# A change to a kernel

A Trainium2 kernel in raw Bass. Each change is traced through the code before it is run; then its result is given, and at the end why.

## The inputs

From the reference program:

~~~python
kernel_name = 'mk_gps_d1_gnn_r8_17e58e'
~~~

The reference program's inputs, by name, type and shape:

~~~text
x: float32 [1250, 512]
src: int32 [21250]
dst: int32 [21250]
edge_weight: float32 [21250]
L0_gnn_Wm: float32 [512, 256]
L0_gnn_bm: float32 [256]
L0_gnn_W1: float32 [512, 128]
L0_gnn_b1: float32 [128]
L0_gnn_gamma: float32 [128]
L0_gnn_beta: float32 [128]
L0_gnn_W2: float32 [128, 512]
L0_gnn_b2: float32 [512]
L0_mix_Wq: float32 [512, 512]
L0_mix_bq: float32 [512]
L0_mix_Wk: float32 [512, 512]
L0_mix_bk: float32 [512]
L0_mix_Wv: float32 [512, 512]
L0_mix_bv: float32 [512]
L0_mix_Wp: float32 [512, 512]
L0_mix_bp: float32 [512]
L0_ffn_Ws: float32 [512, 8]
L0_ffn_bs: float32 [8]
L0_ffn_W1: float32 [8, 512, 256]
L0_ffn_b1: float32 [8, 256]
L0_ffn_W2: float32 [8, 256, 512]
L0_ffn_b2: float32 [8, 512]
~~~

## The kernel

This version passes the check below. Parts that the changes do not touch are left out, as marked.

~~~python
from contextlib import ExitStack
import math
import numpy as np
import concourse.bass as bass
import concourse.mybir as mybir
F32 = mybir.dt.float32
I32 = mybir.dt.int32
I16 = mybir.dt.int16
F16 = mybir.dt.float16
F32R = mybir.dt.float32r
ALU = mybir.AluOpType
ACT = mybir.ActivationFunctionType
X = mybir.AxisListType.X
N, D, NE = 1250, 512, 21250
TP, NT = 125, 10
KD = D // 128
H, DH = 8, 64
MD, GH = D // 2, D // 4
# ... lines 19 to 28 left out
WIN = 250
NW = N // WIN
AW = WIN + 1
NB = NT * NW
# ... lines 33 to 40 left out
RS, VT, VD = 7, 4, 3
# ... lines 42 to 57 left out
for _n, _w in (("ident", 128), ("ones", 128), ("cols", WIN), ("buck", NB), ("chunks", 2), ("trash", 1),
# ... lines 59 to 62 left out
for _n, _w in (("before", 128), ("buck", 2 * NB), ("cols", WIN), ("ones", 128)):
# ... lines 64 to 66 left out
for _n, _w in (("q", D), ("k", D), ("p", D), ("g2", D), ("s", E), ("m", MD)):
# ... lines 68 to 71 left out
for _n, _w in (("gamma", 1), ("beta", 1), ("g1", 1), ("b1", KF * E), ("ws", KD * E), ("w2g", D)):
# ... lines 73 to 75 left out
for _n, _w in (("wmt", 2 * D), ("w1g", KD * GH), ("bm", 2)):
# ... lines 77 to 80 left out
WP = WN + MD
# ... lines 82 to 93 left out
def build(nc, x, edge_src, edge_dst, edge_w, consts, halves, biases, small, fold, wqkv, wp, bvt, w1f, w2f, b2f, out):
    with ExitStack() as ctx:
        def sb(name, shape, dt=F32):
            return ctx.enter_context(nc.sbuf_tensor(name, shape, dt))
        def sem(name):
            return ctx.enter_context(nc.semaphore(name))
# ... lines 100 to 115 left out
        def bias(name):
            a, w = BIAS[name]
            return bia[0:TP, a:a + w]
        def little(name):
            a, w = SMALL[name]
            return sml[:, a:a + w]
        ident, ones = const("ident"), const("ones")
        before, zero_col = half("before"), half("before")[:, 0:1]
        base = (nc.sbuf_usable_end - 4 * REGION) // 32 * 32
        def place(name, col, shape, dt=F32):
            return nc.alloc_sbuf_tensor_at(name, shape, dt, offset=base + 4 * col)
# ... lines 127 to 134 left out
        msg = place("msg", 29656, [TP, NT, MD])
# ... lines 136 to 165 left out
        adjw = adj[:, 0:NB * AW].rearrange("p (t w n) -> p t w n", t=NT, w=NW)
        adjT_hi = place("adjT_hi", 13560, [TP, NT, N], F32R)
        adjT_lo = [place(f"adjT_lo{w}", c, [TP, NT, WIN], F32R) for w, c in enumerate((32216, 0, 2512, 5024, 7536))]
        out_hi = place("out_hi", 34720, [TP, NT, GH], F32R)
        out_lo = place("out_lo", 29656, [TP, NT, MD], F32R)
        col_2 = place("col_2", 14560, [128, WIN, 2], F16)
        chunk_1h = place("chunk_1h", 14816, [TP, RS, NCH, 2], F16)
        row_one = place("row_one", 16328, [TP, 2, CH, 2], F16)
        row_1h = place("row_1h", 16584, [TP, RS, VT, CH, 2], F16)
        got = place("got", 32216, [128, NCH, RW])
        got_h = got[:, :, :].bitcast(F16)
        keys = place("keys", 33728, [128, 2, NCH], F16)
        parts = place("parts", 33944, [128, PAIRS // PB, WT, 2 * PB], F16)
# ... lines 179 to 186 stand in the diff
        upd = place("upd", 27584, [TP, 2, D])
        x2T = place("x2T", 28608, [128, 2, KD, TP])
        w1_sb = [place("w1a", 36568, [128, KD // 2, E * F]), place("w1b", 20480, [128, KD // 2, E * F])]
        w2_hi = place("w2_hi", 0, [128, KF, E * D], F32R)
        w2_raw = place("w2_raw", 8192, [128, KF, E * D])
        w2_lo = place("w2_lo", 8192, [128, KF, E * D], F32R)
        b2_sb = place("b2_sb", 16384, [128, E * D])
        row_hot = place("row_hot", 25136, [TP, NT, CH], F16)
        chunk_tag = place("chunk_tag", 25776, [TP, NT, NC], F16)
        rec_c = rec_all[:, 0:RING * W_ROW].rearrange("p (r n) -> p r n", r=RING)
# ... lines 197 to 229 left out
        rinv = sb("rinv", [TP, NT])
# ... lines 231 to 246 left out
        idf = sb("idf", [128, NC])
        out_i = sb("out_i", [128, NC], I32)
        get_i = sb("get_i", [128, NC], I32)
        banks = ctx.enter_context(nc.psum_tensor("banks", [128, 8, 512], F32))
        bank = [banks[:, i, :] for i in range(8)]
        flat_banks = banks[:, :, :].rearrange("p b n -> p (b n)")
        def ctx_at(h):
            s = 64 * (h % 2)
            return bank[7][s:s + 64, h // 2 * (DH + 1):(h // 2 + 1) * (DH + 1)]
        def num_at(t, half):
# ... lines 257 to 266 stand in the diff
            return bank[4 + t % 2]
        def piece(a, i):
            half = E * D // 2
            return a[:, i // 2, i % 2 * half:(i % 2 + 1) * half]
        w1g = fld[:, FOLD["w1g"][0]:FOLD["w1g"][0] + KD * GH].rearrange("p (a k n) -> p a k n", a=2, k=2)
        wmt = fld[:, 0:2 * D].rearrange("p (k n) -> p k n", k=2)
        bm_col = fld[:, FOLD["bm"][0]:FOLD["bm"][0] + 2]
        ld_const, ld_half, ld_edge, ld_w, ld_bias, ld_small, ld_fold = (
            sem("ld_const"), sem("ld_half"), sem("ld_edge"), sem("ld_w"), sem("ld_bias"), sem("ld_small"),
            sem("ld_fold"))
# ... lines 277 to 299 left out
            sem("top_ok"), sem("exp_ok"), sem("soft_ok"), sem("qT_ps"), sem("qT_ok"), sem("ctx_ps"), sem("ctx_ok"),
            sem("ctxd_zero"))
        row_ps, row_ok = sem("row_ps"), sem("row_ok")
        hrec_ok, q_unit = sem("hrec_ok"), sem("q_unit")
        num_ps, num_used, ao_ok, aoT_ps, aoT_ok, mix_ps, mix_ok = (
            sem("num_ps"), sem("num_used"), sem("ao_ok"), sem("aoT_ps"), sem("aoT_ok"), sem("mix_ps"), sem("mix_ok"))
        sort_one, sort_act = sem("sort_one"), sem("sort_act")
        key_ok, sort_hot, sort_ps, part_ok, col_ok, one_ok, batch_ok, chunk_ps, win_ok = (
            sem("key_ok"), sem("sort_hot"), sem("sort_ps"), sem("part_ok"), sem("col_ok"), sem("one_ok"),
            sem("batch_ok"), sem("chunk_ps"), sem("win_ok"))
# ... lines 310 to 318 stand in the diff
            sem("log_ok"), sem("lexp_ok"), sem("route_ok"), sem("route_ps"))
        fac_ok, fac_st, id_ok, exp_of = (
            sem("fac_ok"), sem("fac_st"), sem("id_ok"), sem("exp_of"))
        w2_hi_ok, w2_lo_ok, hT_hi_ok, hT_lo_ok = (
            sem("w2_hi_ok"), sem("w2_lo_ok"), sem("hT_hi_ok"), sem("hT_lo_ok"))
        xs_ok, xsT_ps, xsT_ok, h_ps, h_ok, hc_ps, gelu_ok, y_ps, y_ok, o_ok = (
            sem("xs_ok"), sem("xsT_ps"), sem("xsT_ok"), sem("h_ps"), sem("h_ok"), sem("hc_ps"), sem("gelu_ok"),
            sem("y_ps"), sem("y_ok"), sem("o_ok"))
        v_step = sem("v_step")
# ... lines 328 to 333 left out
        def ctx_copies(copy, h):
            s = slice(64 * h, 64 * h + 64)
# ... lines 336 to 340 left out
        def _(sp):
            def edges(v):
                return v.rearrange("(p c) -> p c", p=TP)
            split(sp, lambda a, b: src_i[a:b], lambda a, b: edges(edge_src)[a:b], ld_edge)
            split(sp, lambda a, b: dst_i[a:b], lambda a, b: edges(edge_dst)[a:b], ld_edge)
            split(sp, lambda a, b: wraw[a:b], lambda a, b: edges(edge_w)[a:b], ld_w)
            sp.dma_start(hlf[:, :], halves).then_inc(ld_half, 16)
            sp.dma_start(cst[:, :], consts).then_inc(ld_const, 16)
            xv = x.rearrange("(t p) d -> p t d", p=TP)
            def load_x(i):
                t0, t1 = X_PARTS[i]
                split(sp, lambda a, b: rec[a:b, t0:t1, :], lambda a, b: xv[a:b, t0:t1, :], ld_x[i])
            def load_w(i):
                a = i * D
                sp.dma_start(w_raw[:, :, a:a + D], wqkv[:, :, a:a + D]).then_inc(ld_wm[i], 16)
            load_x(0)
            sp.wait_ge(zeros_set, 1)
            slots_v = slots.rearrange("(p a n) k -> p a (n k)", p=128, a=6)
            sp.dma_start(slots_v, zeros[:, :].unsqueeze(1).to_broadcast([128, 6, 72])).then_inc(slot_zero, 16)
            load_w(0)
            sp.dma_start(fld[:, :], fold).then_inc(ld_fold, 16)
# ... lines 362 to 364 left out
            sp.dma_start(bia[:, 0:BIAS1], biases[0:BIAS1].partition_broadcast(128)).then_inc(ld_bias, 16)
            load_x(2)
            sp.dma_start(wp_raw[:, :, :], wp).then_inc(ld_wp, 16)
            sp.dma_start(bv_col[:, :], bvt).then_inc(ld_wp, 16)
            sp.dma_start(bia[:, BIAS1:BIAS2], biases[BIAS1:BIAS2].partition_broadcast(128)).then_inc(ld_bias2, 16)
            sp.dma_start(sml[:, :], small).then_inc(ld_small, 16)
            sp.wait_ge(mix_ps, NT)
            sp.wait_ge(slot_st, 16 * P0)
            sp.dma_start(got[:, :, :], slots.rearrange("(p c) k -> p c k", p=128)).then_inc(ld_got, 16)
# ... lines 374 to 381 stand in the diff
            for t in range(NT):
                sp.wait_ge(x1_ok, t + 1)
                split(sp, lambda a, b: x1_rows[t * TP + a:t * TP + b, 0:D], lambda a, b: rec[a:b, t, :], x1_st)
            sp.wait_ge(fac_ok, 1)
            sp.dma_start(x1_rows.rearrange("(t p) n -> p t n", p=TP)[:, :, D:W_ROW],
                         factors[:, :, :]).then_inc(fac_st, 16)
        @block.gpsimd
        def _(pool):
            pool.memset(zeros[:, :], 0.0).then_inc(zeros_set, 1)
            pool.wait_ge(w_exp, 1)
            pool.tensor_scalar(w_least[:, :], wraw[:, :], E_ANY, E_LEAST, ALU.mult, ALU.min).then_inc(w_up_ok, 1)
# ... lines 393 to 431 left out
        def _(pe):
# ... lines 433 to 435 left out
            pe.transpose(bank[3][0:1, 0:TP], top[:, 0:1], ident[0:TP, 0:TP]).then_inc(top_row, 1)
# ... lines 437 to 446 left out
            pe.matmul(bank[3][0:TP, 256:256 + NB], ident[:, TP:TP + 1].to_broadcast([128, TP]), upto[:, :],
                      start=True, stop=True).then_inc(total_ps, 1)
            def fold_turn(m):
                for k in range(2):
                    mm = pe.matmul(bank[(5, 7)[m // 2]][:, m % 2 * MD:(m % 2 + 1) * MD].rearrange("p (a n) -> p a n", a=2),
                                   wmt[:, k, m * 128:(m + 1) * 128], w1g[:, :, k, :],
                                   start=(k == 0 and m % 2 == 0), stop=(k == 1), skip_group_check=True)
                if m % 2 == 1:
                    mm.then_inc(fold_ps, 1)
            def x_turn(t):
# ... lines 457 to 459 left out
                for k in range(KD):
                    mm = pe.transpose(bank[0][:, k * TP:(k + 1) * TP], xn[:, t % 2, k * 128:(k + 1) * 128],
                                      ident[0:TP, 0:TP])
# ... lines 463 to 469 left out
            def project(t):
                pe.wait_ge(xT_ok, t + 1)
                pe.wait_ge(xT_lo_ok, t + 1)
                for b, a, n, free, done in ((3, 0, D, q_got, q_ps), (4, D, D, k_got, k_ps),
                                            (5, 2 * D, D, v_ok, v_ps), (6, 3 * D, MD, m_ok, m_ps)):
# ... lines 475 to 488 left out
            def context(t):
# ... lines 490 to 495 left out
                for k in range(KD):
                    mm = pe.transpose(bank[1][:, k * TP:(k + 1) * TP], q_sb[:, t, k * 128:(k + 1) * 128],
                                      ident[0:TP, 0:TP])
                mm.then_inc(qT_ps, 1)
                for h in range(H):
                    mm = pe.matmul(ctx_at(h), k_sb[:, r, h * DH:(h + 1) * DH], v_sb[:, r, h, :],
                                   start=(t == 0 and h < 2), stop=(t == NT - 1), skip_group_check=True)
# ... lines 503 to 506 left out
            for k in range(2):
                mm = pe.matmul(bank[4][0:TP, 0:MD].rearrange("p (a n) -> p a n", a=2),
                               bm_col[:, k:k + 1].to_broadcast([128, TP]), w1g[:, :, k, :],
# ... lines 510 to 521 left out
            def bias_row(k):
                return pe.matmul(bank[6][0:TP, :], bv_col[:, k:k + 1].to_broadcast([128, TP]), wp_raw[:, k, :],
# ... lines 524 to 527 left out
            pe.wait_ge(ld_small, 16)
            for k in range(KD):
                pe.matmul(bank[5][0:TP, 256:256 + E], ones[:, 0:TP], little("ws")[:, k * E:(k + 1) * E], start=(k == 0),
                          stop=(k == KD - 1), skip_group_check=True)
            pe.wait_ge(own_ok, 1)
            pe.transpose(bank[5][0:8, 0:TP], of_c[:, 0:4, :].rearrange("p a i -> p (a i)"), ident[0:TP, 0:TP]
# ... lines 534 to 543 left out
            def ao_turn(t):
# ... lines 545 to 551 left out
                for k in range(KD):
                    mm = pe.transpose(bank[5 + t % 2][:, k * TP:(k + 1) * TP], ao[:, t % 2, k * 128:(k + 1) * 128],
                                      ident[0:TP, 0:TP])
# ... lines 555 to 582 left out
            for n in range(PCOLS // 2):
                pe.wait_ge(sort_hot, n + 1)
                pe.wait_ge(sort_act, n + 1)
                for j in range(2):
                    for v in range(VT):
                        mm = pe.matmul(bank[1 - v // 2][:, v % 2 * NCH:(v % 2 + 1) * NCH], row_1h[:, n % RS, v, :, j],
                                       chunk_1h[:, n % RS, :, j], start=(n == 0 and j == 0 and v % 2 == 0),
                                       stop=(n == PCOLS // 2 - 1 and j == 1), skip_group_check=True)
                mm.then_inc(sort_ps, 1)
            pe.wait_ge(slot_st, 16 * P0)
            for _ in range(RUN_UP):
                pe.matmul(bank[IDLE_IN][:, 0:WIN], ident, const("cols"), start=True, stop=True)
# ... lines 595 to 604 left out
            for p in range(PAIRS):
# ... lines 606 to 613 left out
                pe.matmul(flat_banks[:, bass.ds(at_new, 1)], before, zero_col, start=True, stop=False,
                          skip_group_check=True)
# ... lines 616 to 618 left out
                for j in range(2):
                    at_in = pe.snap(in_at[(2 * p + j) % BATCH], min_val=512 * WB0, max_val=512 * (WB0 + WBANKS - 1) + AW)
                    for i in range(WT):
                        mm = pe.matmul(flat_banks[:, bass.ds(at_in, AW)], s_hot[:, n % DB, i, q, :, j],
                                       d_hot[:, n % DB, q, :, j], start=False, stop=(i == WT - 1), skip_group_check=True)
                mm.then_inc(chunk_ps, 1)
            def adj_turn(t, part_):
                n = 3 * t + part_
                lo, hi = (0, 4, 8)[part_], (4, 8, 10)[part_]
                if n >= 3:
                    pe.wait_ge(turn_v, n - 2)
                for j in range(lo, hi):
# ... lines 631 to 640 stand in the diff
            pe.wait_ge(win_ok, PAIRS)
# ... lines 642 to 670 stand in the diff
                    pe.wait_ge(hidT_ok, w)
                for i in range(2):
                    mm = pe.transpose(bank[1][:, i * TP:(i + 1) * TP], hid[:, w % 2, i, :], ident[0:TP, 0:TP])
                mm.then_inc(hT_ps, 1)
            def hid_out(t):
                pe.wait_ge(hidT_ok, t // 2 + 1)
                if t >= 2:
                    pe.wait_ge(upd_ok, t - 1)
                pe.matmul(upd_at(t), hidT[:, t // 2 % 2, t % 2 * TP:(t % 2 + 1) * TP], little("w2g"),
                          start=True, stop=True).then_inc(upd_ps, 1)
            def x2_turn(t):
                pe.wait_ge(x1_ok, t + 1)
                if t >= 2:
                    pe.wait_ge(x2T_ok, t - 1)
                for k in range(KD):
                    mm = pe.transpose(x2_at(t)[:, k * TP:(k + 1) * TP], rec[:, t, k * 128:(k + 1) * 128],
                                      ident[0:TP, 0:TP])
                mm.then_inc(x2T_ps, 1)
            def route(t):
                pe.wait_ge(x2T_ok, t + 1)
                for k in range(KD):
                    mm = pe.matmul(bank[6][0:TP, t * E:(t + 1) * E], x2T[:, t % 2, k, :], ws[:, k, :],
                                   start=(k == 0), stop=(k == KD - 1), skip_group_check=True)
                mm.then_inc(log_ps, 1)
            pe.wait_ge(ld_small, 16)
            pe.wait_ge(turn_v, 3 * NT)
            pe.wait_ge(out_split, 2)
            def both(step, w):
# ... lines 699 to 715 stand in the diff
            hid_back(NW - 1)
            both(route, 1)
            both(x2_turn, 2)
            both(hid_out, NW - 1)
            both(route, 2)
            both(x2_turn, 3)
            both(route, 3)
            both(x2_turn, 4)
            both(route, 4)
            pe.wait_ge(route_ok, 1)
            for t in range(NT):
                n = NT - t
                mm = pe.matmul(bank[7][0:TP, (t + 1) * E:(NT + 1) * E].rearrange("p (a e) -> p a e", a=n),
                               half("ones")[0:TP, 0:TP], oh16[:, t:t + 1, :].to_broadcast([TP, n, E]), start=(t == 0),
                               stop=False, skip_group_check=True)
            mm = pe.matmul(bank[7][0:TP, 0:NT * E], half("before")[0:TP, 0:TP], oh16[:, :, :].rearrange("p t e -> p (t e)"),
                           start=False, stop=True, skip_group_check=True)
# ... lines 733 to 737 left out
            for _ in range(MOE_UP):
                pe.matmul(bank[5][:, 0:WIN], ident, const("cols"), start=True, stop=True)
            def xs_turn(c):
# ... lines 741 to 743 left out
                for k in range(KD):
                    mm = pe.transpose(bank[7 * (c % 2)][:, k * CH:(k + 1) * CH], xs[:, c % 2, k * 128:(k + 1) * 128], ident)
# ... lines 746 to 756 left out
            def h_turn(c):
# ... lines 758 to 760 left out
                for f in range(KF):
                    mm = pe.transpose(bank[2][:, f * CH:(f + 1) * CH], h_sb[:, c % 2, f * 128:(f + 1) * 128], ident)
# ... lines 763 to 787 left out
        def _(dve):
            steps = [0]
            def own_step(ins):
                ins.then_inc(v_step, 1)
                steps[0] += 1
                dve.wait_ge(v_step, steps[0])
            dve.wait_ge(ld_edge, 64)
            dve.tensor_scalar(s_hi[:, :], src_i[:, :], float(DIV), None, ALU.mult)
            own_step(dve.tensor_scalar(d_hi[:, :], dst_i[:, :], float(DIV), None, ALU.mult))
            dve.tensor_scalar(s_hi[:, :], s_hi[:, :], 17, None, ALU.logical_shift_right)
            own_step(dve.tensor_scalar(d_hi[:, :], d_hi[:, :], 18, None, ALU.logical_shift_right))
            dve.scalar_tensor_tensor(bucket[:, 0:EC], s_hi[:, :], float(NW), d_hi[:, :], ALU.mult, ALU.add)
# ... lines 800 to 804 left out
            for i, b in enumerate(MARKED):
                a = MARKED[i - 1] if i else 0
                for n in range(a, b):
                    shape = [TP, NB, LC // 2, 2]
                    last = dve.tensor_tensor(hot[:, n, :, :].rearrange("p b (c j) -> p b c j", j=2),
                                             bucket[:, n * LC:n * LC + LC].rearrange("p (c j) -> p c j", j=2).unsqueeze(1)
                                             .to_broadcast(shape),
                                             half("buck")[0:TP, :].rearrange("p (b j) -> p b j", j=2).unsqueeze(2)
                                             .to_broadcast(shape), ALU.is_equal)
                last.then_inc(hot_ok, 1)
                if i == 0:
                    dve.wait_ge(top_row, 1)
                    own_step(dve.tensor_reduce(top[0:1, 1:2], bank[3][0:1, 0:TP], X, ALU.max))
                    dve.tensor_scalar(top[0:1, 2:3], top[0:1, 1:2], 0.0, -1.0, ALU.max, ALU.mult).then_inc(top_col, 1)
            dve.scalar_tensor_tensor(record_h[:, :, 0], s_hi[:, :], -float(TP), src_i[:, :], ALU.mult, ALU.add).then_inc(key_ok, 1)
            dve.scalar_tensor_tensor(record_h[:, :, 1], d_hi[:, :], -float(WIN), dst_i[:, :], ALU.mult, ALU.add).then_inc(key_ok, 1)
            dve.wait_ge(key_ok, 2)
            dve.memset(run[:, :, :], 0.0)
            def x_scales(g):
# ... lines 824 to 826 left out
                dve.scalar_tensor_tensor(nmr[:, a:b], x_sum[:, 1, a:b], math.sqrt(D), rstd[:, a:b], ALU.mult,
                                         ALU.mult).then_inc(rstd_ok, 1)
# ... lines 829 to 843 left out
            own_step(dve.scalar_tensor_tensor(run[:, :, 0], prs[:, 2, :], float(CH), upto[0:TP, :], ALU.mult, ALU.add))
            def pick(i):
# ... lines 846 to 849 left out
                own_step(dve.tensor_tensor(slot_p[:, :, :].rearrange("p b c -> p (b c)"), flat, marks, ALU.mult))
                dve.tensor_copy(run[:, :, 0], run[:, :, LC - 1])
                left = NB
                while left > LEFT:
                    half_ = -(-left // 2)
                    own_step(dve.tensor_tensor(slot_p[:, 0:half_, :], slot_p[:, 0:half_, :], slot_p[:, left - half_:left, :],
                                               ALU.max))
                    left = half_
# ... lines 858 to 860 left out
            def finish_lots(i, j):
# ... lines 862 to 867 left out
                own_step(dve.tensor_scalar(lot_tmp[:, a:b], s_hi[:, a:b], -float(SLOTS - 1), None, ALU.mult))
                dve.scalar_tensor_tensor(row_i[:, a:b], slot_i[:, a:b], float(NCH), lot_tmp[:, a:b], ALU.mult,
                                         ALU.add).then_inc(lot_ok, j - i)
            def sort_values():
# ... lines 872 to 874 left out
                dve.scalar_tensor_tensor(at_2[:, 0, :], s_hi[:, P0:EC], -float(CH), slot_i[:, P0:EC], ALU.mult, ALU.add)
# ... lines 876 to 879 left out
            def chunk_tables():
# ... lines 881 to 885 left out
                ends = prs[:, 1:2, :].to_broadcast([TP, 2, NB])
                chunks = const("chunks")[0:TP, :].unsqueeze(2).to_broadcast([TP, 2, NB])
                pair = const("chunks")[0:TP, 0:1].to_broadcast([TP, NB])
# ... lines 889 to 897 left out
                own_step(dve.tensor_scalar(of_c[:, 4, 0:1], of_c[:, 2, 1:2], float(NBK - 1), float(BW2), ALU.min, ALU.mult))
                dve.tensor_scalar(bank_i[:, 1, :], bank_i[:, 0, :], 1, None, ALU.logical_shift_right)
                own_step(dve.tensor_scalar(bank_i[:, 3, :], bank_i[:, 2, :], WBANKS - 1, None, ALU.bitwise_and))
                own_step(dve.scalar_tensor_tensor(of_b[:, 3, 0, 0:2], bank_i[:, 1, :], -2.0, of_c[:, 1, :], ALU.mult, ALU.add))
                own_step(dve.tensor_scalar(bank_i[:, 1, :], bank_i[:, 1, :], WBANKS - 1, None, ALU.bitwise_and))
                dve.tensor_scalar(of_b[:, 3, 0, 2:4], bank_i[:, 1, :], 512.0, float(512 * WB0), ALU.mult, ALU.add)
                own_step(dve.tensor_scalar(of_b[:, 3, 0, 4:6], bank_i[:, 3, :], 512.0, None, ALU.mult))
                dve.scalar_tensor_tensor(of_c[:, 0, :], of_b[:, 3, 0, 0:2], float(AW), of_b[:, 3, 0, 2:4], ALU.mult, ALU.add)
                dve.scalar_tensor_tensor(of_b[:, 3, 1, 0:1], of_b[:, 3, 0, 4:5], -512.0 * (IDLE_IN - WB0), of_c[:, 3, 0:1], ALU.add, ALU.mult)
                dve.scalar_tensor_tensor(of_b[:, 3, 1, 1:2], of_b[:, 3, 0, 5:6], -512.0 * (IDLE_OUT - WB0), of_c[:, 3, 1:2], ALU.add, ALU.mult)
                own_step(dve.scalar_tensor_tensor(of_b[:, 3, 1, 2:3], of_c[:, 4, 0:1], const("trash")[0:TP, :], of_c[:, 3, 1:2],
                                                  ALU.subtract, ALU.mult))
# ... lines 910 to 925 left out
            dve.tensor_copy(bias("m"), bank[4][0:TP, 0:MD]).then_inc(fold_ok, 1)
# ... lines 927 to 936 left out
            for t in range(NT):
# ... lines 938 to 941 left out
                def top_of(i, b, a, ps, got_):
                    dve.wait_ge(ps, t + 1)
                    dve.tensor_tensor(a, bank[3 + i][0:TP, :], bias(b), ALU.add).then_inc(got_, 1)
# ... lines 945 to 970 left out
                dve.tensor_tensor(msg[:, t, :], bank[6][0:TP, 0:MD], bias("m"), ALU.add).then_inc(m_ok, 1)
# ... lines 972 to 976 left out
                dve.tensor_tensor(heads[1], heads[1], hrec[:, 1, :].unsqueeze(2).to_broadcast([TP, H, DH]),
                                  ALU.mult).then_inc(soft_ok, 1)
# ... lines 979 to 990 left out
            def attend(t):
# ... lines 992 to 994 left out
                for hf in range(2):
                    last = dve.reciprocal(rden[:, hf, :, :], num_at(t, hf)[:, :, 128:130])
                own_step(last)
                for hf in range(2):
                    last = dve.tensor_tensor(
                        ao[:, t % 2, hf * 256:(hf + 1) * 256].rearrange("p (k h d) -> p k h d", k=2, h=2),
                        num_at(t, hf)[:, :, 0:128].rearrange("p k (h d) -> p k h d", h=2),
                        rden[:, hf, :, :].unsqueeze(3).to_broadcast([TP, 2, 2, DH]), ALU.mult)
                last.then_inc(num_used, 1)
# ... lines 1004 to 1008 left out
            def of_pair(a, n, w):
                return a[:, 2 * n:2 * n + 2].unsqueeze(1).to_broadcast([TP, w, 2])
# ... lines 1011 to 1022 left out
            def sort_parts(n):
                shape = [TP, VD, CH, 2]
                dve.wait_ge(sort_one, n + 1)
                dve.tensor_tensor(row_1h[:, n % RS, 0:VD, :, :], row_one[:, n % 2, :, :].unsqueeze(1).to_broadcast(shape),
                                  sort_v[:, 0:VD, 2 * n:2 * n + 2].unsqueeze(2).to_broadcast(shape), ALU.mult).then_inc(sort_hot, 1)
            def sort_late(n):
# ... lines 1029 to 1035 left out
                dve.tensor_tensor(row_1h[:, n % RS, 0:VD, :, :], row_one[:, n % 2, :, :].unsqueeze(1).to_broadcast(shape),
                                  sort_v[:, 0:VD, 2 * n:2 * n + 2].unsqueeze(2).to_broadcast(shape), ALU.mult)
                dve.tensor_tensor(chunk_1h[:, n % RS, :, :], col_2[0:TP, 0:NCH, :], of_pair(at_2[:, 1, :], n, NCH),
                                  ALU.is_equal).then_inc(sort_hot, 1)
            for t in range(NT):
                attend(t)
                if t == 0:
                    dve.wait_ge(row_ps, 1)
                    dve.wait_ge(ld_bias2, 16)
                    dve.tensor_tensor(bias("p"), bias("p"), bank[6][0:TP, :], ALU.add).then_inc(row_ok, 1)
# ... lines 1046 to 1064 left out
            dve.memset(d_hot[:, :, :, WIN, :], 1.0)
# ... lines 1066 to 1074 left out
            for n, (p0, p1) in enumerate(BATCHES):
# ... lines 1076 to 1080 left out
                dve.tensor_tensor(s_one[:, n % 2, 0:k, :, :], col_2[:, 0:CH, :].unsqueeze(1).to_broadcast([128, k, CH, 2]),
                                  of_keys(0).to_broadcast([128, k, CH, 2]), ALU.is_equal).then_inc(one_ok, 1)
                if n >= DB:
                    dve.wait_ge(chunk_ps, BATCHES[n - DB][1])
                dve.tensor_tensor(d_hot[:, r, 0:k, 0:WIN, :], col_2[:, :, :].unsqueeze(1).to_broadcast([128, k, WIN, 2]),
                                  of_keys(1).to_broadcast([128, k, WIN, 2]), ALU.is_equal)
# ... lines 1087 to 1090 left out
                if k == PB:
                    shape = [128, WT, PB, CH, 2]
                    last = dve.tensor_tensor(s_hot[:, r, :, :, :, :], s_one[:, n % 2, :, :, :].unsqueeze(1).to_broadcast(shape),
                                             both.unsqueeze(3).to_broadcast(shape), ALU.mult)
                else:
                    a = p0 % PB
                    for i in range(WT):
                        last = dve.tensor_tensor(s_hot[:, r, i, 0:k, :, :], s_one[:, n % 2, 0:k, :, :],
                                                 both[:, i, a:a + k, :].unsqueeze(2).to_broadcast([128, k, CH, 2]), ALU.mult)
                last.then_inc(batch_ok, 1)
            dve.wait_ge(win_ok, PAIRS)
            own_step(dve.tensor_reduce(rs[:, :], adjw[:, :, :, WIN], X, ALU.add))
            own_step(dve.tensor_scalar(rse[:, :], rs[:, :], 1e-6 * E_UP, None, ALU.add))
            dve.reciprocal(rinv[:, :], rse[:, :]).then_inc(rinv_ok, 1)
            dve.tensor_scalar(valid[:, :], rs[:, :], 0.0, None, ALU.is_gt)
            dve.wait_ge(rinv_ok, 1)
            def turn_copy(n):
# ... lines 1108 to 1110 left out
                dve.tensor_tensor(adjT_lo[t // 2][:, lo:hi, t % 2 * TP:(t % 2 + 1) * TP],
                                  turn_at(n)[0:TP, 0:(hi - lo) * TP].rearrange("p (j n) -> p j n", j=hi - lo),
                                  adjT_hi[:, lo:hi, t * TP:(t + 1) * TP], ALU.subtract).then_inc(turn_v, 1)
            def scale_in(t):
                a = msg[:, t:t + 2, GH:MD]
                dve.tensor_tensor(a, a, rinv[:, t:t + 2].unsqueeze(2).to_broadcast([TP, 2, GH]), ALU.mult).then_inc(in_ok, 1)
            scale_in(0)
            dve.wait_ge(mix_ok, NT)
            dve.wait_ge(row_ok, 1)
            for t in range(NT):
                if t % 2 == 1 and t + 1 < NT:
                    scale_in(t + 1)
                for n in range(3 * t, 3 * t + 3):
                    turn_copy(n)
                if t == 5:
                    dve.wait_ge(out_split, 1)
                    dve.tensor_tensor(out_lo[:, :, 0:GH], msg[:, :, 0:GH], out_hi[:, :, :], ALU.subtract).then_inc(out_split, 1)
# ... lines 1128 to 1141 stand in the diff
                own_step(last)
                for i in range(2):
                    last = dve.bn_aggr(mv[:, 2 * w + i, :], stat[:, 2 * w + i, :])
                last.then_inc(hvar_ok, 1)
            def hid_norm(w):
                dve.wait_ge(hstd_ok, w + 1)
                own_step(dve.reciprocal(rstd[:, 2 * w:2 * w + 2], std[:, 2 * w:2 * w + 2]))
                if w >= 2:
                    dve.wait_ge(hT_ps, w - 1)
                for i in range(2):
                    t = 2 * w + i
                    last = dve.tensor_scalar(hid[:, w % 2, i, :], comb[:, w % 2, i, :], mv[:, t, 0:1],
                                             rstd[:, t:t + 1], ALU.subtract, ALU.mult)
                last.then_inc(hn_ok, 1)
            def upd_bias(t):
                dve.wait_ge(upd_ps, t + 1)
                if t >= 2:
                    dve.wait_ge(x1_ok, t - 1)
                dve.tensor_tensor(upd[:, t % 2, :], upd_at(t), bias("g2"), ALU.add).then_inc(upd_ok, 1)
            def x1_norm(t):
                dve.wait_ge(relu_ok, t + 1)
                dve.tensor_tensor(rec[:, t, :], rec[:, t, :], upd[:, t % 2, :], ALU.add).then_inc(x1_ok, 1)
                dve.wait_ge(x1_ok, t + 1)
                own_step(dve.bn_stats(stat[:, t, :], rec[:, t, :]))
                dve.bn_aggr(mv[:, t, :], stat[:, t, :]).then_inc(var2_ok, 1)
            for w in range(1, NW + 3):
                if w < NW + 1:
# ... lines 1169 to 1171 left out
                if w < NW + 1:
# ... lines 1173 to 1175 left out
                if 2 <= w < NW + 2:
# ... lines 1177 to 1187 left out
            own_step(dve.scalar_tensor_tensor(factors[:, :, 2], mv[:, :, 0], -1.0, rstd[:, :], ALU.mult, ALU.mult))
            def over_e(a):
                return a.unsqueeze(2).to_broadcast([TP, NT, E])
            own_step(dve.tensor_tensor(shift[:, :, :], over_e(factors[:, :, 2]),
                                       ws_sum[:, :].unsqueeze(1).to_broadcast([TP, NT, E]), ALU.mult))
            own_step(dve.tensor_tensor(shift[:, :, :], shift[:, :, :],
                                       bias("s").unsqueeze(1).to_broadcast([TP, NT, E]), ALU.add))
            dve.wait_ge(log_ps, NT)
            own_step(dve.tensor_tensor(logit[:, :, :], bank[6][0:TP, 0:NT * E].rearrange("p (t e) -> p t e", t=NT),
                                       over_e(rstd[:, :]), ALU.mult))
# ... lines 1198 to 1204 left out
            own_step(dve.tensor_tensor(eq[:, :, :], eq[:, :, :], prefer, ALU.mult))
# ... lines 1206 to 1217 left out
            own_step(dve.scalar_tensor_tensor(eq[:, :, :], ends[:, 0:E].unsqueeze(1).to_broadcast([TP, NT, E]), float(CH),
                                              bank[7][0:TP, 0:NT * E].rearrange("p (t e) -> p t e", t=NT), ALU.mult, ALU.add))
            own_step(dve.tensor_tensor(eq[:, :, :], eq[:, :, :], oh[:, :, :], ALU.mult))
# ... lines 1221 to 1225 left out
            own_step(dve.tensor_copy(row_2[:, :, :], rc_i[:, 0, :].unsqueeze(2).to_broadcast([TP, NT, 2])))
            shape = [TP, NT, CH // 2, 2]
            dve.tensor_tensor(row_hot[:, :, :].rearrange("p t (c j) -> p t c j", j=2),
                              half("cols")[0:TP, 0:CH].rearrange("p (c j) -> p c j", j=2).unsqueeze(1).to_broadcast(shape),
                              row_2[:, :, :].unsqueeze(2).to_broadcast(shape), ALU.is_equal)
            own_step(dve.tensor_tensor(chunk_hot[:, :, :], const("cols")[0:TP, 0:NC].unsqueeze(1).to_broadcast([TP, NT, NC]),
                                       posf[:, 1, :].unsqueeze(2).to_broadcast([TP, NT, NC]), ALU.is_equal))
            dve.tensor_tensor(chunk_tag[:, :, :], chunk_hot[:, :, :],
                              const("tag")[0:TP, :].unsqueeze(2).to_broadcast([TP, NT, NC]), ALU.mult).then_inc(route_ok, 1)
            own_step(dve.tensor_tensor(own[:, :, :], ends[0:1, 1:E + 1].unsqueeze(1).to_broadcast([1, NC, E]),
# ... lines 1236 to 1239 left out
            own_step(dve.tensor_scalar(idf[:, :], bank[6][:, 0:NC], -1.0, float(PADID), ALU.mult, ALU.add))
# ... lines 1241 to 1247 left out
            def finish(c):
# ... lines 1249 to 1255 left out
                dve.scalar_tensor_tensor(o_sb[:, c % 2, :], y_sb[:, c % 2, :],
                                         rec_c[:, c % RING, R_P:R_P + 1], rec_c[:, c % RING, 0:D], ALU.mult, ALU.add).then_inc(o_ok, 1)
# ... lines 1258 to 1273 left out
        def _(act):
            act.wait_ge(ld_const, 16)
            act.activation(std[:, 0:1], const("eps")[0:TP, :], ACT.Sqrt)
            def x_sums(a, b):
                act.wait_ge(ld_x[next(i for i, (_, n) in enumerate(X_PARTS) if a < n)], 32)
                for t in range(a, b):
                    last = act.activation(q_sb[:, t, :], rec[:, t, 0:D], ACT.Copy, accum_out=x_sum[:, 0, t:t + 1])
                last.then_inc(sum_ok, b - a)
                act.wait_ge(sum_ok, b)
                act.activation(x_sum[:, 1, a:b], x_sum[:, 0, a:b], ACT.Copy, scale=-D ** -1.5).then_inc(mean_ok, b - a)
            def x_squares(a, b):
                act.wait_ge(mean_ok, b)
                for t in range(a, b):
                    last = act.activation(q_sb[:, t, :], rec[:, t, 0:D], ACT.Square, bias=x_sum[:, 1, t:t + 1],
                                          scale=D ** -0.5, accum_out=x_sum[:, 2, t:t + 1])
                last.then_inc(var_ok, b - a)
            def x_std(g):
                a, b = STATS[g]
                act.wait_ge(var_ok, b)
                act.activation(std[:, a:b], x_sum[:, 2, a:b], ACT.Sqrt, bias=const("eps")[0:TP, :]).then_inc(std_ok, 1)
            def high_part(i):
                act.wait_ge(ld_wm[i], 16)
                a = i * D
                act.activation(w_hi[:, :, a:a + D], w_raw[:, :, a:a + D], ACT.Copy).then_inc(w_hi_ok, 1)
            def norm(t):
# ... lines 1299 to 1301 left out
                act.activation(xn[:, t % 2, :], rec[:, t, 0:D], ACT.Identity, bias=nmr[:, t:t + 1],
                               scale=rstd[:, t:t + 1]).then_inc(xn_ok, 1)
            def x_copy(t):
# ... lines 1305 to 1307 left out
                act.activation(xT_hi[:, t % 2, :, :],
                               bank[0][:, 0:KD * TP].rearrange("p (k n) -> p k n", k=KD), ACT.Copy).then_inc(xT_ok, 1)
            def q_copy(t):
# ... lines 1311 to 1313 left out
                act.activation(qT[:, :, t * TP:(t + 1) * TP],
                               bank[1][:, 0:KD * TP].rearrange("p (k n) -> p k n", k=KD), ACT.Copy).then_inc(qT_ok, 1)
# ... lines 1316 to 1322 left out
            act.activation(wraw[:, :], wraw[:, :], ACT.Exp, bias=top[:, 3:4]).then_inc(w_exp, 1)
# ... lines 1324 to 1327 left out
            act.activation(record_h[:, :, 2], w_up[:, :], ACT.Copy).then_inc(w_hi16, 1)
# ... lines 1329 to 1332 left out
            for i in range(2):
                act.wait_ge(fold_ps, i + 2)
                act.activation(w_hi[:, 2 * i:2 * i + 2, WN:WP], bank[(5, 7)[i]][:, :].rearrange("p (k n) -> p k n", k=2),
                               ACT.Copy).then_inc(fold_hi, 1)
            x_std(1)
            norm(1)
            def q_scale(t):
                act.wait_ge(hrec_ok, t + 1)
                for h in range(H):
                    ah = q_sb[:, t, h * DH:(h + 1) * DH]
                    last = act.activation(ah, ah, ACT.Copy, scale=hrec[:, 0, h:h + 1])
                last.then_inc(q_unit, 1)
            for t in range(NT):
# ... lines 1346 to 1354 left out
                for i, a in enumerate((q_sb[:, t, :], k_sb[:, t % 2, :])):
                    act.wait_ge(top_ok, 2 * t + i + 1)
                    for h in range(H):
                        ah = a[:, h * DH:(h + 1) * DH]
                        last = act.activation(ah, ah, ACT.Exp, bias=hmax[:, i, h:h + 1], accum_out=hsum[:, i, h:h + 1])
                    last.then_inc(exp_ok, 1)
                    if i == 0 and t + 2 < NT:
                        norm(t + 2)
                if t == NT - 2:
                    act.wait_ge(ld_wp, 32)
                    act.wait_ge(pick_ok, 5)
                    act.activation(wp_hi[:, :, :], wp_raw[:, :, :], ACT.Copy).then_inc(wp_hi_ok, 1)
# ... lines 1367 to 1369 left out
                act.activation(v_sb[:, t % 2, :, 0:DH], bank[5][0:TP, :].rearrange("p (h n) -> p h n", h=H),
                               ACT.Copy).then_inc(v_ok, 1)
# ... lines 1372 to 1377 left out
            ctx_copies(lambda dst, src: act.activation(dst, src, ACT.Copy), 1).then_inc(ctx_ok, 1)
            act.wait_ge(m_ps, NT)
            act.activation(col_2[:, :, :], half("cols").unsqueeze(2).to_broadcast([128, WIN, 2]), ACT.Copy).then_inc(col_ok, 1)
            def act_parts(n):
# ... lines 1382 to 1384 left out
                for j in range(2):
                    last = act.activation(row_1h[:, n % RS, VD, :, j], row_one[:, n % 2, :, j], ACT.Copy,
                                          scale=sort_f[:, 2 * n + j:2 * n + j + 1])
                last.then_inc(sort_act, 1)
            for t in range(NT):
# ... lines 1390 to 1392 left out
                act.activation(xT_hi[:, t % 2, :, :],
                               bank[5 + t % 2][:, 0:KD * TP].rearrange("p (k n) -> p k n", k=KD),
                               ACT.Copy).then_inc(aoT_ok, 1)
# ... lines 1396 to 1407 left out
            for p in range(PAIRS):
# ... lines 1409 to 1417 left out
                act.activation(adj[:, bass.ds(w, BW2)], flat_banks[0:TP, bass.ds(out_at, BW2)], ACT.Copy
                               ).then_inc(win_ok, 1)
            def turn_copy(n):
                t, part_ = n // 3, n % 3
                lo, hi = (0, 4, 8)[part_], (4, 8, 10)[part_]
                act.wait_ge(turn_ps, n + 1)
                act.activation(adjT_hi[:, lo:hi, t * TP:(t + 1) * TP],
                               turn_at(n)[0:TP, 0:(hi - lo) * TP].rearrange("p (j n) -> p j n", j=hi - lo),
                               ACT.Copy).then_inc(turn_a, 1)
            for t in range(NT):
                for n in range(3 * t, 3 * t + 3):
                    turn_copy(n)
# ... lines 1430 to 1445 stand in the diff
                               bias=const("eps")[0:TP, :]).then_inc(hstd_ok, 1)
            def hid_relu(w):
                act.wait_ge(hT_ps, w + 1)
                if w >= 2:
                    act.wait_ge(upd_ps, 2 * w - 2)
                act.activation(hidT[:, w % 2, :], bank[1][:, 0:WIN], ACT.Relu, bias=little("beta"),
                               scale=little("gamma")).then_inc(hidT_ok, 1)
            def relu(t):
                act.wait_ge(upd_ok, t + 1)
                act.activation(upd[:, t % 2, :], upd[:, t % 2, :], ACT.Relu, scale=valid[:, t:t + 1]).then_inc(relu_ok, 1)
            def x2_copy(t):
                act.wait_ge(x2T_ps, t + 1)
                if t >= 2:
                    act.wait_ge(log_ps, t - 1)
                act.activation(x2T[:, t % 2, :, :],
                               x2_at(t)[:, 0:KD * TP].rearrange("p (k n) -> p k n", k=KD), ACT.Copy).then_inc(x2T_ok, 1)
            def w2_high(i):
                act.wait_ge(ld_w2k[i], 16)
                act.activation(piece(w2_hi, i), piece(w2_raw, i), ACT.Copy).then_inc(w2_hi_ok, 1)
            act.wait_ge(ld_small, 16)
            def both(step, w):
# ... lines 1467 to 1481 stand in the diff
                    both(relu, w - 2)
                if w < NW - 1:
                    hid_relu(w - 1)
            both(x2_copy, 1)
            hid_std(NW - 1)
            hid_relu(NW - 1)
            both(relu, NW - 2)
            both(x2_copy, 2)
            both(relu, NW - 1)
# ... lines 1491 to 1494 left out
            act.activation(std[:, :], mv[:, :, 1], ACT.Sqrt, bias=const("eps")[0:TP, :]).then_inc(std2_ok, 1)
            act.wait_ge(log_ok, 1)
            act.activation(logit[:, :, :], logit[:, :, :], ACT.Exp).then_inc(lexp_ok, 1)
            def xs_norm(c):
# ... lines 1499 to 1501 left out
                act.activation(xs[:, c % 2, :], rec_c[:, c % RING, 0:D], ACT.Identity, bias=rec_c[:, c % RING, R_NM:R_NM + 1],
                               scale=rec_c[:, c % RING, R_RS:R_RS + 1]).then_inc(xs_ok, 1)
            def xs_copy(c):
# ... lines 1505 to 1507 left out
                act.activation(xsT[:, c % 2, :, :], bank[7 * (c % 2)][:, :].rearrange("p (k n) -> p k n", k=KD),
                               ACT.Copy).then_inc(xsT_ok, 1)
            def gelu(c):
# ... lines 1511 to 1514 left out
                for f in range(KF):
                    b1 = little("b1").rearrange("p (f e) -> p f e", f=KF)
                    act.activation(hT[:, c % 2, f, :], bank[2][:, f * CH:(f + 1) * CH], ACT.Gelu,
                                   bias=b1[:, f, bass.ds(e, 1)]).then_inc(gelu_ok, 1)
                act.wait_ge(gelu_ok, 2 * c + 2)
                act.activation(hT_hi[:, c % 2, :, :], hT[:, c % 2, :, :], ACT.Copy).then_inc(hT_hi_ok, 1)
# ... lines 1521 to 1535 left out
def constants():
# ... lines 1537 to 1541 left out
    put("ident", np.eye(128))
    put("ones", 1.0)
    put("cols", np.arange(WIN)[None, :])
# ... lines 1545 to 1552 left out
def half_constants():
# ... lines 1554 to 1560 left out
    put("cols", np.arange(WIN)[None, :])
# ... lines 1562 to 1596 left out
~~~

## The check

Each version is built for the chip and then run in the instruction-level simulator with its race detector on. The run must end, and the outputs must be finite and agree with the reference within bounds. A version can fail by a data race, a semaphore race, a deadlock, NaN or inf, wrong values, a read of memory that it has not written, or a refusal by the build. The simulator fills memory that was never written with NaN and refuses most reads of bytes that still belong to an earlier tile. The race detector takes semaphore waits and drains, with what follows from them, as order. Queue order serves between TensorE's matmuls and transposes, except in the row-tile case below; on another engine it does not order a compute instruction's write after an earlier compute instruction's read, whatever the distance. It also counts as data races, when nothing orders them, two engines on one PSUM bank and 32-partition quadrant, reads included; two matmuls from different row tiles of one tiling mode into one bank and quadrant; and two Pool instructions in which different Q7 cores both read or both write the same 16 partitions, the cores being counted from each operand's start partition. A wait on an engine's compute instruction covers its earlier compute instructions. Most reads of SBUF or PSUM bytes last written under another tensor's name are refused, padding included.

## Change 1, to the kernel above

~~~diff
--- before.py
+++ after.py
@@ -179,8 +179,7 @@
         d_hot = place("d_hot", 16064, [128, DB, PB, AW, 2], F16)
         s_one = place("s_one", 20088, [128, 2, PB, CH, 2], F16)
         s_hot = place("s_hot", 21112, [128, DB, WT, PB, CH, 2], F16)
-        hidc = place("hidc", 26064, [128, 2, WIN])
-        hido = place("hido", 40664, [128, 2, WIN])
+        hin = place("hin", 10240, [TP, NW, 2, GH])
         comb = place("comb", 36008, [TP, 2, 2, GH])
         hid = place("hid", 26568, [TP, 2, 2, GH])
         hidT = place("hidT", 27080, [128, 2, WIN])
@@ -257,10 +256,10 @@
             return bank[((3, 2), (4, 7))[t % 2][half]][0:TP, 0:260].rearrange("p (k n) -> p k n", k=2)
         def turn_at(n):
             return bank[n % 3]
-        def hid_at(w):
-            return bank[3 + w][:, 0:WIN]
-        def hid_to(w):
-            return bank[3 + w][:, 256:256 + WIN]
+        def in_at_of(n):
+            return bank[3 + n // 2][0:TP, n % 2 * MD:n % 2 * MD + GH]
+        def out_at_of(n):
+            return bank[3 + n // 2 if n >= 2 else 0][0:TP, n % 2 * MD + GH:(n % 2 + 1) * MD]
         def upd_at(t):
             return bank[2 + t % 2][0:TP, :]
         def x2_at(t):
@@ -310,9 +309,9 @@
         rinv_ok, in_ok, in_ps, turn_ps, turn_a, turn_v, out_split = (
             sem("rinv_ok"), sem("in_ok"), sem("in_ps"), sem("turn_ps"), sem("turn_a"), sem("turn_v"),
             sem("out_split"))
-        hidi_ok, comb_ok = sem("hidi_ok"), sem("comb_ok")
-        hid_ps, hidc_ok, hn_ps, hvar_ok, hstd_ok, hn_ok, hT_ps, hidT_ok, upd_ps, upd_ok, relu_ok, x1_ok = (
-            sem("hid_ps"), sem("hidc_ok"), sem("hn_ps"), sem("hvar_ok"), sem("hstd_ok"), sem("hn_ok"), sem("hT_ps"),
+        hin_ok, comb_ok = sem("hin_ok"), sem("comb_ok")
+        hid_ps, hvar_ok, hstd_ok, hn_ok, hT_ps, hidT_ok, upd_ps, upd_ok, relu_ok, x1_ok = (
+            sem("hid_ps"), sem("hvar_ok"), sem("hstd_ok"), sem("hn_ok"), sem("hT_ps"),
             sem("hidT_ok"), sem("upd_ps"), sem("upd_ok"), sem("relu_ok"), sem("x1_ok"))
         var2_ok, std2_ok, x2T_ps, x2T_ok, log_ps, log_ok, lexp_ok, route_ok, route_ps = (
             sem("var2_ok"), sem("std2_ok"), sem("x2T_ps"), sem("x2T_ok"), sem("log_ps"),
@@ -374,8 +373,10 @@
             sp.wait_ge(sort_hot, PCOLS // 2)
             sp.wait_ge(sort_act, PCOLS // 2)
             sp.dma_start(w1_sb[0][:, :, :], w1f[:, 0:KD // 2, :]).then_inc(ld_w1, 16)
-            sp.wait_ge(hid_ps, NW)
+            sp.wait_ge(hid_ps, NT)
             for i in range(4):
+                if i == 1:
+                    sp.wait_ge(comb_ok, NW)
                 sp.dma_start(piece(w2_raw, i), piece(w2f, i)).then_inc(ld_w2k[i], 16)
             sp.dma_start(w1_sb[1][:, :, :], w1f[:, KD // 2:KD, :]).then_inc(ld_w1, 16)
             sp.dma_start(b2_sb[:, :], b2f.partition_broadcast(128)).then_inc(ld_b2, 16)
@@ -631,10 +632,13 @@
                     mm = pe.transpose(turn_at(n)[0:TP, (j - lo) * TP:(j - lo + 1) * TP],
                                       adjw[:, t, j // 2, j % 2 * TP:(j % 2 + 1) * TP], ident[0:TP, 0:TP])
                 mm.then_inc(turn_ps, 1)
+            def in_bias(n):
+                pe.matmul(in_at_of(n), little("g1").to_broadcast([128, TP]), ident, start=(n % 2 == 0), stop=False,
+                          skip_group_check=True)
             def inward(t):
-                for w in range(NW):
-                    mm = pe.matmul(hid_at(w), msg[:, t, GH:MD], adjw[:, t, w, 0:WIN], start=(t == 0),
-                                   stop=(t == NT - 1), skip_group_check=True)
+                for n in range(NT):
+                    mm = pe.matmul(in_at_of(n), adjw[:, t, n // 2, n % 2 * TP:(n % 2 + 1) * TP], msg[:, t, GH:MD],
+                                   start=False, stop=(t == NT - 1), skip_group_check=True)
                 if t == NT - 1:
                     mm.then_inc(in_ps, 1)
             pe.wait_ge(mix_ok, NT)
@@ -642,29 +646,26 @@
             for t in range(NT):
                 for part_ in range(3):
                     adj_turn(t, part_)
+                if t == 0:
+                    pe.wait_ge(ld_small, 16)
+                    for n in range(NT):
+                        in_bias(n)
                 if t % 2 == 0:
                     pe.wait_ge(in_ok, t // 2 + 1)
                 inward(t)
             ws = little("ws").rearrange("p (k e) -> p k e", k=KD)
-            def outward(w, half_):
-                if w >= 1 and half_ == 0:
-                    pe.wait_ge(hidi_ok, w)
-                for j in range(5 * half_, 5 * half_ + 5):
-                    cols = slice(w * WIN, (w + 1) * WIN)
-                    pe.matmul(hid_to(w), out_hi[:, j, :], adjT_hi[:, j, cols], start=False, stop=False, skip_group_check=True)
-                    pe.matmul(hid_to(w), out_hi[:, j, :], adjT_lo[w][:, j, :], start=False, stop=False, skip_group_check=True)
-                    mm = pe.matmul(hid_to(w), out_lo[:, j, 0:GH], adjT_hi[:, j, cols], start=False,
+            def outward(n):
+                cols = slice(n * TP, (n + 1) * TP)
+                if n >= 2:
+                    pe.wait_ge(hin_ok, n // 2 + 1)
+                low = slice(n % 2 * TP, (n % 2 + 1) * TP)
+                for j in range(NT):
+                    pe.matmul(out_at_of(n), adjT_hi[:, j, cols], out_hi[:, j, :], start=(n == 0 and j == 0), stop=False, skip_group_check=True)
+                    pe.matmul(out_at_of(n), adjT_hi[:, j, cols], out_lo[:, j, 0:GH], start=False, stop=False,
+                              skip_group_check=True)
+                    mm = pe.matmul(out_at_of(n), adjT_lo[n // 2][:, j, low], out_hi[:, j, :], start=False,
                                    stop=(j == NT - 1), skip_group_check=True)
-                if half_ == 1:
-                    mm.then_inc(hid_ps, 1)
-            def hid_turn(w):
-                pe.wait_ge(hidc_ok, w + 1)
-                if w >= 1:
-                    pe.wait_ge(comb_ok, w)
-                for i in range(2):
-                    pe.transpose(bank[0][0:TP, i * GH:(i + 1) * GH], hidc[:, w % 2, i * TP:(i + 1) * TP], ident)
-                    mm = pe.transpose(bank[0][0:TP, (2 + i) * GH:(3 + i) * GH], hido[:, w % 2, i * TP:(i + 1) * TP], ident)
-                mm.then_inc(hn_ps, 1)
+                mm.then_inc(hid_ps, 1)
             def hid_back(w):
                 pe.wait_ge(hn_ok, w + 1)
                 if w >= 1:
@@ -699,17 +700,14 @@
                 step(2 * w)
                 step(2 * w + 1)
             for w in range(NW):
-                outward(w, 0)
-                if w >= 1:
-                    hid_turn(w - 1)
+                outward(2 * w)
                 if w == NW - 1:
                     both(x2_turn, 0)
-                outward(w, 1)
+                outward(2 * w + 1)
                 if w >= 2:
                     both(hid_out, w - 2)
                 if w >= 1:
                     hid_back(w - 1)
-            hid_turn(NW - 1)
             both(route, 0)
             both(x2_turn, 1)
             both(hid_out, NW - 2)
@@ -1128,14 +1126,13 @@
                 last = dve.tensor_tensor(rec[:, t, :], rec[:, t, :], bias("p"), ALU.add)
             own_step(last)
             def hid_var(w):
-                dve.wait_ge(hn_ps, w + 1)
+                dve.wait_ge(hid_ps, 2 * w + 2)
+                dve.wait_ge(hin_ok, w + 1)
                 for i in range(2):
-                    t = 2 * w + i
-                    last = dve.tensor_scalar(comb[:, w % 2, i, :], bank[0][0:TP, (2 + i) * GH:(3 + i) * GH], rinv[:, t:t + 1], None,
-                                             ALU.mult)
-                own_step(last)
-                dve.tensor_tensor(comb[:, w % 2, :, :], comb[:, w % 2, :, :],
-                                  bank[0][0:TP, 0:2 * GH].rearrange("p (i n) -> p i n", i=2), ALU.add).then_inc(comb_ok, 1)
+                    n = 2 * w + i
+                    last = dve.scalar_tensor_tensor(comb[:, w % 2, i, :], out_at_of(n), rinv[:, n:n + 1], hin[:, w, i, :], ALU.mult,
+                                                    ALU.add)
+                last.then_inc(comb_ok, 1)
                 dve.wait_ge(comb_ok, w + 1)
                 for i in range(2):
                     last = dve.bn_stats(stat[:, 2 * w + i, :], comb[:, w % 2, i, :])
@@ -1430,16 +1427,8 @@
                 if t == 4:
                     act.activation(out_hi[:, :, :], msg[:, :, 0:GH], ACT.Copy).then_inc(out_split, 1)
             def hid_in(w):
-                if w >= 2:
-                    act.wait_ge(hn_ps, w - 1)
-                return act.activation(hidc[:, w % 2, :], hid_at(w), ACT.Identity, bias=little("g1"))
-            def hid_copy(w):
-                act.wait_ge(hid_ps, w + 1)
-                if w == 0:
-                    hid_in(0)
-                if w >= 2:
-                    act.wait_ge(hn_ps, w - 1)
-                act.activation(hido[:, w % 2, :], hid_to(w), ACT.Copy).then_inc(hidc_ok, 1)
+                act.activation(hin[:, w, :, :], bank[3 + w][0:TP, :].rearrange("p (i a) -> p i a", i=2)[:, :, 0:GH],
+                               ACT.Copy).then_inc(hin_ok, 1)
             def hid_std(w):
                 act.wait_ge(hvar_ok, w + 1)
                 act.activation(std[:, 2 * w:2 * w + 2], mv[:, 2 * w:2 * w + 2, 1], ACT.Sqrt,
@@ -1467,15 +1456,12 @@
                 step(2 * w)
                 step(2 * w + 1)
             act.wait_ge(in_ps, 1)
-            hid_in(1).then_inc(hidi_ok, 1)
-            hid_copy(0)
+            for w in range(NW):
+                hid_in(w)
             for w in range(1, NW):
-                if w + 1 < NW:
-                    hid_in(w + 1).then_inc(hidi_ok, 1)
                 if w == NW - 1:
                     both(x2_copy, 0)
                 hid_std(w - 1)
-                hid_copy(w)
                 if w == NW - 1:
                     hid_relu(w - 1)
                 if w >= 2:
~~~

### Trace

1. The diff, in order.
   - `hidc`/`hido` go; `hin` is placed at column 10240, [125, 5, 2, 128].
   - `hid_at`/`hid_to` become `in_at_of(n)`/`out_at_of(n)`: banks 3..7, with bank 0 for outward n = 0, 1.
   - Semaphores `hidi_ok`, `hidc_ok`, `hn_ps` go; `hin_ok` comes.
   - SP waits `hid_ps` NT, then `comb_ok` NW before w2 piece 1.
   - PE gains `in_bias`; `inward` and `outward` swap operands; `hid_turn` goes.
   - DVE `hid_var` reads PSUM and `hin` directly.
   - Act `hid_in` copies to `hin`; `hid_copy` goes.

2. Names and shapes. The tuple with `hid_ps` has ten names and ten `sem(...)` calls. With GH = 128 and MD = 256, `in_at_of(n)` is 125 partitions, columns 0..127 (even n) or 256..383 (odd n), of bank 3 + n//2. `out_at_of(n)` is columns 128..255 or 384..511. Each output stays in one bank and the slices are disjoint.

3. Is the algebra preserved? `in_bias`: lhsT is g1 broadcast to [128, 125], rhs `ident`, so row i column j is g1[j], the old per-feature bias. `inward`: lhsT `adjw[:, t, n // 2, ...]` is [125, 125], rhs `msg[:, t, GH:MD]` is [125, 128]; the result is the transpose of the old product. `outward`: `adjT_hi[:, j, n*125:(n+1)*125]` against `out_hi`, the same against `out_lo`, and `adjT_lo[n // 2][:, j, low]` against `out_hi`: the same three terms, both operands F32R. n = 9 reads columns 1125..1249 and low columns 125..249. `hid_var` gives out × `rinv` + `hin`, the old combination. Equal.

4. Do the accumulation flags hold? The Trainium skill's PSUM page says `first_mm` clears bits over the whole bank on the written quadrants, and a later write without it overwrites where the bit is clear. `in_bias(2)` starts bank 4, covering all four quadrants; `in_bias(3)` overwrites columns 256..383. `inward` has `start=False` from t = 0 and adds to the bias. Columns 128..255 and 384..511 stay clear, so the first matmul of `outward(2)` and of `outward(3)` overwrites. Bank 0: n = 0, j = 0 starts; n = 1 finds 384..511 clear. No start cuts into an open sum.

5. Are banks 3..7 and 0 free when written? `in_bias` runs after `pe.wait_ge(win_ok, PAIRS)` and `mix_ok` NT, and `ld_small` is waited. It now precedes the `in_ok` wait, but between the window phase and `scale_in(0)` the printed DVE code touches only SBUF. `outward(0)` into bank 0, a turn bank, follows `turn_v` 30. Both placements stand.

6. Can Act's bank reads meet PE writes? Act waits `in_ps` 1, then reads banks 3..7 in order. PE at n = 2 waits `hin_ok` 2 (bank 4 read), at n = 4 waits 3, at n = 8 waits 5. Bank 3 is next written by `hid_out(1)` in trip w = 2, after `hin_ok` 3, which covers `hid_in(0)`. Those reads are ordered.

7. Can DVE's bank reads meet PE? `hid_var(w)` waits `hid_ps` 2w+2, so both halves of its bank are complete. Bank 0 is not written again in the hid phase. `x2_turn(0)` and `(1)` write banks 4 and 5 in trip 4; trip 3 ended with `hid_back(2)`, waiting `hn_ok` 3, which follows `hid_var(2)` on DVE. `route` writes bank 6 after `hid_back(3)` waited `hn_ok` 4, after `hid_var(3)`. Bank 7 is reused only after `route_ok`, past `hid_var(4)`. Every reuse has a wait behind it.

8. Did the removed `hn_ps` wait protect `comb`? `hid_var(2)` rewrites slot 0, which `hid_norm(0)` read on DVE, and DVE queue order does not serve. `hid_var(2)` waits `hid_ps` 6, from `outward(5)` in trip 2; trip 1 ended with `hid_back(0)`, waiting `hn_ok` 1. So `hid_norm(0)` is complete. For w = 4, `hid_ps` 10 follows `hid_back(2)` and `hn_ok` 3. The `comb_ok` wait still precedes `bn_stats`, and one increment on the second instruction covers the first. The chain replaces the lost wait.

9. Who owns the bytes of `hin`, 10240..11519? The placement of `adj` is left out; the `adjT_lo` columns 0, 2512, 5024, 7536 match its rows at 2510 per two t, suggesting it begins at 0, with rows 8 and 9 at 10040..12549. PE's last reads of them precede `in_ps`, which Act waits; DVE's row sum precedes `in_ok`, which PE waited. `adjT_lo[4]` ends at 10036 and `adjT_hi` begins at 13560, so live tenants miss it. `hid_in(w)` writes all of `hin[:, w]` before `hin_ok` w+1, which DVE waits.

10. When does w2 overwrite it? The places 0, 8192, 16384 and 20480 give E·D = 4096 and KF = 2, so a piece is 2048 columns. Piece 0 is 8192..10239, below `hin`, and overlaps `adjT_lo[4]`, guarded by `hid_ps` 10. Piece 1 is 10240..12287, guarded by `comb_ok` 5, after the last `hin` read. Pieces 2, 3, w1b and b2 follow on SP. The split is exact to the column.

11. Could it hang? PE at n = 2..9 needs only Act's copies after `in_ps`. `hid_var(w)` now needs PE trip w instead of the later `hid_turn(w)`. `x2_turn(0)` in trip 4 needs `x1_ok`, through `hid_out(0)` in trip 2 and `relu(0)` in Act trip 2, before Act's `x2_copy(0)`. The DVE loop body is left out, but `hid_turn(4)` formerly came after that same `x2_turn`, so the needs do not grow. SP's `comb_ok` wait blocks nothing that DVE needs for it. No cycle appears.

12. Operands. `scalar_tensor_tensor` takes one PSUM tensor, an SBUF tensor and a [125, 1] scalar; the SBUF operands start at partition 0. The ScalarE read of PSUM is fp32. F32R weights of 125 columns are new at this site; the Trainium skill does not give a parity rule for them.

13. Forecast: a pass. The riskiest new access is `hin` inside the w2 region, closed by `sp.wait_ge(comb_ok, NW)` at i == 1; next is the `comb` rewrite, closed through `hid_back`'s `hn_ok` wait. Residual risk lies in left-out placements and in a builder rule for F32R operands.

Verdict before the run: it passes the check (chance of passing: 85 in 100).

### Result

The version passed the check.

## Why change 1 passed

A near version failed with a data race:

~~~text
PsumBankConflict: PSUM bank conflict (core 0): Activation READ(banks) and the earlier PE WRITE(banks) both use PSUM bank 3, partitions 0-31, and nothing orders them: the earlier instruction is PE instruction #1876 and engine Activation is only synchronized with PE instructions through #1856.
Prior Instruction I-4989 :  PE Matmult out=[dt.float32@banks_set+1664:[[4096, 125], [1, 128]]] in=[dt.float32r@out_lo_92_set+1536:[[2560, 125], [1, 128]], dt.float32r@adjT_hi_85_set+7500:[[12500, 125], [1, 125]]] start_tensor_calc=False stop_tensor_calc=False tile_size=(128, 128) tile_position=(0, 0) 
[cut]
~~~

From that version to this one (the hunks that bear on the fault; 5 others are left out):

~~~diff
--- before.py
+++ after.py
@@ -260,5 +260,5 @@
             return bank[3 + n // 2][0:TP, n % 2 * MD:n % 2 * MD + GH]
         def out_at_of(n):
-            return bank[3 + n // 2][0:TP, n % 2 * MD + GH:(n % 2 + 1) * MD]
+            return bank[3 + n // 2 if n >= 2 else 0][0:TP, n % 2 * MD + GH:(n % 2 + 1) * MD]
         def upd_at(t):
             return bank[2 + t % 2][0:TP, :]
@@ -655,7 +657,9 @@
             def outward(n):
                 cols = slice(n * TP, (n + 1) * TP)
+                if n >= 2:
+                    pe.wait_ge(hin_ok, n // 2 + 1)
                 low = slice(n % 2 * TP, (n % 2 + 1) * TP)
                 for j in range(NT):
-                    pe.matmul(out_at_of(n), adjT_hi[:, j, cols], out_hi[:, j, :], start=False, stop=False, skip_group_check=True)
+                    pe.matmul(out_at_of(n), adjT_hi[:, j, cols], out_hi[:, j, :], start=(n == 0 and j == 0), stop=False, skip_group_check=True)
                     pe.matmul(out_at_of(n), adjT_hi[:, j, cols], out_lo[:, j, 0:GH], start=False, stop=False,
                               skip_group_check=True)
~~~

The tightest place was Activation's copy of the inward halves out of banks 3 to 7 while PE goes on to `outward`. After `act.wait_ge(in_ps, 1)`, `hid_in(0)` reads bank 3, and nothing makes `outward(0)` wait for that read.

The near version shows this. Offset 1664 is 3·512 + 128, the near version's `out_at_of(0)`. Operand offsets 7500 = 6·1250 and 1536 = 6·256 make it j = 6, the `out_lo` matmul. That is the twentieth matmul of `outward(0)`, and #1876 − #1856 = 20, so #1856 is likely the last `inward` matmul, which carries `in_ps`. The reader is likely `hid_in(0)`.

Here `3 + n // 2 if n >= 2 else 0` sends n = 0 and 1 to bank 0, with `start=(n == 0 and j == 0)` clearing its bits. For later n, `pe.wait_ge(hin_ok, n // 2 + 1)` puts the copy of that bank before the write.

The kernel before the change read bank 3 only after `hid_ps`, and held the other banks with `hidi_ok`.

The deciding rule is that two engines may not use one bank and quadrant unordered. The message states it, and the Trainium skill's PSUM page agrees.

On a chip. No chip run of this version is shown, and a pass in the simulator leaves that open.

The trace in hindsight. Steps 4 and 6 decided it: step 4 gives bank 0 its start flag, and step 6 pairs each `hin_ok` count with its bank and finds bank 3's next write in `hid_out(1)`, after `hin_ok` 3. Step 13 ranks `hin` against w2 as the riskiest access; the near run puts the proven hazard at bank 3, which step 6 had closed. Step 9 rests on a left-out placement of `adj`, inferred from 2510 columns per two rows. Step 11 rests partly on the left-out DVE loop, and step 13 admits left-out placements. The pass settles those for the simulator, and step 12's F32R doubt for the build.

To carry over. When a change lets one engine evacuate part of a PSUM bank while TensorE starts a new group in other columns of it in the same quadrants, check for each bank, the first included, that a wait or a different bank separates them; disjoint columns do not.
